# A change to a kernel

A Trainium2 kernel in raw Bass. Each change is traced through the code before it is run; then its result is given, and at the end why.

## The inputs

From the reference program:

~~~python
kernel_name = 'mk_decoder_postln_d2_seqx_r4_54d250'
~~~

The reference program's inputs, by name, type and shape:

~~~text
x: float32 [4, 1024, 256]
ctx_768: float32 [4, 77, 192]
L0_attn_w_attn: float32 [256, 768]
L0_attn_b_attn: float32 [768]
L0_attn_la_attn: float32 [256, 16]
L0_attn_lb_attn: float32 [16, 768]
L0_attn_w_proj: float32 [256, 256]
L0_attn_b_proj: float32 [256]
L0_attn_la_proj: float32 [256, 16]
L0_attn_lb_proj: float32 [16, 256]
L0_attn_kv_scale: float32 []
L0_attn_kv_zero_point: float32 []
L0_xattn_Wq: float32 [256, 256]
L0_xattn_bq: float32 [256]
L0_xattn_Wk: float32 [192, 256]
L0_xattn_bk: float32 [256]
L0_xattn_Wv: float32 [192, 256]
L0_xattn_bv: float32 [256]
L0_xattn_Wo: float32 [256, 256]
L0_xattn_bo: float32 [256]
L0_ffn_w1: float32 [1024, 256]
L0_ffn_conv_w: float32 [1024, 1, 3]
L0_ffn_conv_b: float32 [1024]
L0_ffn_w2: float32 [256, 1024]
L1_attn_A: float32 [64]
L1_attn_B_w: float32 [64, 256]
L1_attn_B_b: float32 [64]
L1_attn_C_w: float32 [256, 64]
L1_attn_C_b: float32 [256]
L1_attn_D_w: float32 [256, 256]
L1_attn_D_b: float32 [256]
L1_xattn_Wq: float32 [256, 1024]
L1_xattn_Wk: float32 [192, 1024]
L1_xattn_Wv: float32 [192, 1024]
L1_xattn_Wo: float32 [1024, 256]
L1_xattn_bo: float32 [256]
L1_ffn_ln1_g: float32 [256]
L1_ffn_ln1_b: float32 [256]
L1_ffn_w1: float32 [1024, 256]
L1_ffn_b1: float32 [1024]
L1_ffn_ln2_g: float32 [1024]
L1_ffn_ln2_b: float32 [1024]
L1_ffn_w2: float32 [256, 1024]
L1_ffn_b2: float32 [256]
~~~

## The kernel

This version passes the check below. Parts that the changes do not touch are left out, as marked.

~~~python
from contextlib import ExitStack
import numpy as np
import concourse.bass as bass
from concourse import mybir
from concourse.alu_op_type import AluOpType as ALU
F32 = mybir.dt.float32
BF16 = mybir.dt.bfloat16
ACT = mybir.ActivationFunctionType
AX = mybir.AxisListType
B, S, D = 4, 1024, 256
P = 128
NT = B * S // P
NC = S // P
KD = D // P
H0, DH0 = 16, 16
NCTX, DC = 77, 192
HID = 1024
KH = HID // P
# ... lines 19 to 21 left out
SC = H0 * NCTX
VR, VN = 112, SC // 112
BANK = 512
# ... lines 25 to 30 left out
class Stage:
    def __init__(self, nc, name):
        self.nc, self.name, self.held = nc, name, []
    def sems(self, names):
        got = [self.nc.alloc_semaphore(f"{self.name}_{n}") for n in names.split()]
        self.held += got
        return got
    def slots(self, name, n):
        return self.sems(" ".join(f"{name}{u}" for u in range(n)))
    def end(self):
        self.nc.all_engine_barrier()
        self.nc.clear_and_free_semaphores(self.held)
        self.nc.all_engine_barrier()
def decoder(nc, A, out):
    V, G, C, T, SP = nc.vector, nc.gpsimd, nc.scalar, nc.tensor, nc.sync
    top = ExitStack()
    def sb(ctx, name, shape, dt=F32):
        return ctx.enter_context(nc.sbuf_tensor(name, shape, dt))
    def ring(ctx, name, n, shape, dt=F32):
        return [sb(ctx, f"{name}{u}", shape, dt) for u in range(n)]
    PS = top.enter_context(nc.psum_tensor("PS", [P, 8 * BANK], F32))
    def bank(i, n=1):
        return PS[:, i * BANK:(i + n) * BANK]
    X = sb(top, "X", [P, NT, D])
    ident = sb(top, "ident", [P, P])
# ... lines 56 to 61 left out
        at = (i % B) * S + (i // B) * P
        return slice(at, at + P)
    def row(name):
        return A[name].partition_broadcast(P)
# ... lines 66 to 70 left out
    class Norm:
        def __init__(self, st, ctx, name, width, n=4):
            self.n, self.k, self.w = n, -(-width // BANK), min(BANK, width)
            self.six = ring(ctx, f"{name}_six", n, [P, 2, 6])
            self.mv, self.ve = ring(ctx, f"{name}_mv", n, [P, 2]), ring(ctx, f"{name}_ve", n, [P, 1])
            self.rs = ring(ctx, f"{name}_rs", n, [P, 1])
            self.stats_done, self.aggr_done, self.ve_done, self.rstd_done = st.sems(
                f"{name}_stats {name}_aggr {name}_ve {name}_rstd")
# ... lines 79 to 96 left out
    class Quant:
        def __init__(self, st, ctx, name, n=4):
            self.n = n
            self.amax, self.qs = ring(ctx, f"{name}_amax", n, [P, 1]), ring(ctx, f"{name}_qs", n, [P, 1])
            self.max_done, self.level_done, self.inv_done, self.scaled_done = st.sems(
                f"{name}_max {name}_level {name}_inv {name}_scaled")
# ... lines 103 to 118 left out
    st = Stage(nc, "init")
    i_zero, i_ident = st.sems("zero ident")
    def pool_init():
        G.memset(ident[:, :], 0.0).then_inc(i_zero, 1)
        G.wait_ge(i_zero, 1)
        G.affine_select(out=ident[:, :], in_=ident[:, :], compare_op=ALU.not_equal, fill=1.0,
                        base=0, pattern=[[-1, P]], channel_multiplier=1).then_inc(i_ident, 1)
# ... lines 126 to 144 left out
    def project_qkv():
        ctx, st = ExitStack(), Stage(nc, "qkv")
        w = sb(ctx, "wqkv", [P, KD, 3 * D])
        bqk, bv = sb(ctx, "bqk", [P, 4]), sb(ctx, "bv", [P, D])
# ... lines 149 to 163 left out
        def sp():
# ... lines 165 to 308 left out
    def self_attention():
        ctx, st = ExitStack(), Stage(nc, "attn")
# ... lines 311 to 313 left out
        nm, n1 = ring(ctx, "nm", 2, [P, 2, NC]), ring(ctx, "n1", 2, [P, 2, NC])
# ... lines 315 to 323 left out
        ROWS = [(0, 0, 1, 0), (1, 0, 2, 1), (2, 0, 3, 2), (3, 0, 4, 3), (4, 0, 4, 4), (4, 4, 1, 8),
# ... lines 325 to 327 left out
        NR, NK = len(ROWS), len(KEYS)
# ... lines 329 to 341 left out
        def sp():
            def load(i):
# ... lines 344 to 348 left out
                for e in range(2):
                    for j in range(3):
                        rows, of = slice(64 * e + 16 * j, 64 * e + 16 * j + 16), slice(r0 + 16 * e, r0 + 16 * e + 16)
# ... lines 352 to 365 left out
        def pe():
# ... lines 367 to 369 left out
            def maxima(c):
# ... lines 371 to 377 left out
                if i < PAIRS:
                    if n == 0:
                        T.wait_ge(pair_in[i % R], 16 * 12 * (i // R + 1))
                    qt, k0, w, _ = ROWS[n]
                    for e in range(2):
                        u, rows = row_unit(c, e), slice(64 * e, 64 * e + 48)
# ... lines 384 to 386 left out
            def by_key(n, pr):
# ... lines 388 to 395 left out
                for at, (kt, q0, w) in zip(cols, KEYS[k]):
                    for e in range(2):
                        if at == 0 and u0 + e >= 3:
                            T.wait_ge(e_done, u0 + e - 2)
                        rows = slice(64 * e, 64 * e + 51)
# ... lines 401 to 409 left out
            def weighted(n, half):
                q, k, at = n // NK, n % NK, 0
# ... lines 412 to 457 left out
        def dve():
# ... lines 459 to 461 left out
            def maxima(c):
# ... lines 463 to 469 left out
                if i < PAIRS:
                    qt, k0, w, slot = ROWS[n]
# ... lines 472 to 484 left out
            def outputs(q, half):
# ... lines 486 to 490 left out
                rows = X[:, :, :].rearrange("p (c b) d -> p b c d", b=B)[:, b, 4 * half:4 * half + 4, 64 * g:64 * g + 64]
# ... lines 492 to 529 left out
        def pool():
            G.memset(maskw[:, :], 0.0).then_inc(m_zero, 1)
            G.wait_ge(m_zero, 1)
            G.affine_select(out=maskw[:, BANK - P:], in_=maskw[:, BANK - P:], compare_op=ALU.is_ge, fill=NEG,
                            base=0, pattern=[[-1, P]], channel_multiplier=1).then_inc(m_made, 1)
            G.memset(maskf[:, :], 0.0).then_inc(m_zero, 1)
            G.wait_ge(m_zero, 2)
            G.affine_select(out=maskf[:, :], in_=maskf[:, :], compare_op=ALU.is_ge, fill=NEG,
                            base=0, pattern=[[1, P]], channel_multiplier=-1).then_inc(m_made, 1)
# ... lines 539 to 567 left out
    class Ternary:
        def __init__(self, ctx, name, dram, rows, cols):
            self.name, self.dram, self.rows, self.cols = name, dram, rows, cols
            self.wT = sb(ctx, name, [P, cols // P, rows], BF16)
            self.scale = sb(ctx, name + "_scale", [P, 1])
        def host(self, st, ctx, first, raw, rounded, behind=None):
# ... lines 574 to 581 left out
        def sp(self):
            if self.behind:
                SP.wait_ge(self.behind.wb_done, 2)
            SP.dma_start(self.raw[:, :].rearrange("p (k n) -> p k n", n=self.cols),
                         self.dram.rearrange("(k p) n -> p k n", p=P)).then_inc(self.w_in, 16)
        def dve(self, s):
            k = s - self.first
            if k == 0:
                V.wait_ge(self.w_in, 16)
                V.tensor_reduce(self.part[:, :], self.raw[:, :], AX.X, ALU.add, apply_absolute_value=True).then_inc(self.summed, 1)
            if k == 2:
                V.wait_ge(self.copied, 1)
                V.tensor_scalar(self.scale[:, :], self.sum[:, :], 1.0 / (self.rows * self.cols), 1e-5, ALU.mult, ALU.max).then_inc(self.scaled, 1)
                V.wait_ge(self.scaled, 1)
                V.reciprocal(self.inv[:, :], self.scale[:, :]).then_inc(self.inv_done, 1)
# ... lines 597 to 609 left out
        def pe(self, s):
            k = s - self.first
            if k == 1:
                T.wait_ge(self.summed, 1)
                T.matmul(bank(3)[:, 0:1], ones[:, :], self.part[:, :], start=True, stop=True).then_inc(self.turned, 1)
            if 10 <= k < 14:
                T.wait_ge(self.wb_done, 2)
                tb, kr = bank(3)[:, 0:D].bitcast(BF16), self.rows // P
                for i in range(4):
                    c, r = divmod(4 * (k - 10) + i, kr)
                    last = T.transpose(tb[:, i * P:(i + 1) * P], self.wb[:, r * self.cols + c * P:r * self.cols + (c + 1) * P], identb[:, :])
                last.then_inc(self.turned, 1)
# ... lines 622 to 627 left out
        def act(self, s):
            k = s - self.first
            if k == 1:
                C.wait_ge(self.turned, 1)
                C.copy(self.sum[:, :], bank(3)[:, 0:1]).then_inc(self.copied, 1)
            if 10 <= k < 14:
                C.wait_ge(self.turned, k - 8)
                C.copy(self.wT[:, :, :].rearrange("p a b -> p (a b)")[:, (k - 10) * BANK:(k - 9) * BANK],
                       bank(3)[:, 0:D].bitcast(BF16)).then_inc(self.copied, 1)
    class Recurrence:
        def __init__(self, ctx):
            self.BU = self.ST = sb(ctx, "ST", [P, 2, S])
            self.aexp, self.bb = sb(ctx, "aexp", [P, 1]), sb(ctx, "bb", [P, 1])
            self.BwT, self.CwT = sb(ctx, "BwT", [P, KD, STATE]), sb(ctx, "CwT", [P, D])
            self.DwT, self.cd = sb(ctx, "DwT", [P, KD, D]), sb(ctx, "cd", [P, D])
            self.zero = sb(ctx, "zero", [P, 1])
            self.st, self.t = Stage(nc, "rec"), 0
            self.fed, self.step = self.st.sems("fed step")
        def act_states(self, n):
            for t in range(self.t, min(S, self.t + n)):
                if t % P == 0:
                    C.wait_ge(self.fed, B * (t // P) + B)
                for m in range(2):
                    if t:
                        C.wait_ge(self.step, 2 * t - 1 + m)
                    C.activation(self.ST[:, m, t:t + 1], self.ST[:, m, t - 1:t] if t else self.zero[:, :], ACT.Tanh,
                                 bias=self.BU[:, m, t:t + 1], scale=self.aexp[:, :]).then_inc(self.step, 1)
# ... lines 655 to 660 left out
        def sp(self):
            for h in range(2):
                rows = slice(64 * h, 64 * h + 64)
                SP.dma_start(self.aexp[rows, :], A["L1_attn_A"].rearrange("(n a) -> n a", a=1)).then_inc(self.w_in, 16)
                SP.dma_start(self.bb[rows, :], A["L1_attn_B_b"].rearrange("(n a) -> n a", a=1)).then_inc(self.w_in, 16)
                SP.dma_start(self.cwt[:, :, h, :], A["L1_attn_C_w"].rearrange("(k p) n -> p k n", p=P)).then_inc(self.w_in, 16)
            SP.dma_start(self.bw[:, :], A["L1_attn_B_w"]).then_inc(self.w_in, 16)
            SP.dma_start(self.dw[:, :, :], A["L1_attn_D_w"].rearrange("(k p) n -> p k n", p=P)).then_inc(self.w_in, 16)
            SP.dma_start(self.cd[:, :], row("L1_attn_C_b")).then_inc(self.w_in, 16)
            SP.dma_start(self.db[:, :], row("L1_attn_D_b")).then_inc(self.w_in, 16)
        def dve(self, s):
            if s == self.first:
                V.memset(self.zero[:, :], 0.0)
                V.wait_ge(self.w_in, 160)
                V.tensor_add(self.cd[:, :], self.cd[:, :], self.db[:, :])
        def pe(self, s):
            k, to = s - self.first, bank(3)[:, 0:D]
            if 0 <= k < 4:
                T.wait_ge(self.w_in, 160)
                for i in range(KD):
                    if k == 0:
                        last = T.transpose(to[:, i * STATE:(i + 1) * STATE], self.bw[:, i * P:(i + 1) * P], ident[0:STATE, 0:STATE])
                    elif k == 1:
                        last = T.transpose(to[:, i * P:(i + 1) * P], self.cwt[:, i, :, :].rearrange("p a n -> p (a n)"), ident[:, :])
                    else:
                        last = T.transpose(to[:, i * P:(i + 1) * P], self.dw[:, i, (k - 2) * P:(k - 1) * P], ident[:, :])
                last.then_inc(self.turned, 1)
# ... lines 688 to 690 left out
        def act(self, s):
            k, of = s - self.first, bank(3)[:, 0:D]
            if 0 <= k < 4:
                C.wait_ge(self.turned, k + 1)
                if k == 0:
                    C.activation(self.aexp[:, :], self.aexp[:, :], ACT.Exp)
                    C.copy(self.BwT[:, :, :], of[:, 0:P].rearrange("p (k n) -> p k n", k=KD)).then_inc(self.copied, 1)
                elif k == 1:
                    C.copy(self.CwT[:, :], of).then_inc(self.copied, 1)
                else:
                    C.copy(self.DwT[:, k - 2, :], of).then_inc(self.copied, 1)
    class Cross:
        def __init__(self, layer):
# ... lines 704 to 711 left out
            L, nblk = self.L, self.nblk
            self.bo, self.hm, self.bcol = sb(ph, L + "bo", [P, D]), sb(ph, L + "hm", [P, self.hb]), sb(ph, L + "bcol", [P, 3, nblk])
            if self.narrow:
                self.KX = sb(ph, L + "KX", [P, nblk, B, self.wdt])
                self.VB = sb(ph, L + "VB", [VR, len(self.meets), B, P])
                self.wq = sb(ph, L + "wq", [P, KD, self.inner])
                self.wo = sb(ph, L + "wo", [P, nblk, D])
# ... lines 719 to 721 left out
        def prepare(self, act_more):
            self.act_more = act_more
            pre = ExitStack()
            self.ctxT = sb(pre, self.L + "ctxT", [P, 2, B * NCTX])
            self.kT = sb(pre, self.L + "kT", [P, self.nblk, B * NCTX])
            if not self.narrow:
                self.wo = sb(pre, self.L + "wo", [P, self.nblk, D])
            self.keys()
            self.values()
            pre.close()
# ... lines 732 to 737 left out
        def keys(self):
            L, nblk, hb, wdt, dh, narrow = self.L, self.nblk, self.hb, self.wdt, self.dh, self.narrow
            inner, hm, bcol, ctxT, kT = self.inner, self.hm, self.bcol, self.ctxT, self.kT
            st, pre = Stage(nc, L + "keys"), ExitStack()
            ctx_s, wk = sb(pre, L + "ctx", [NCTX, B, DC]), sb(pre, L + "wk", [P, 2, inner])
            if narrow:
                wq = self.wq
            else:
                wq = sb(pre, L + "wq", [P, KD, inner])
                wqT, KXs = sb(pre, L + "wqT", [P, KD, inner]), ring(pre, L + "KXs", 2, [P, nblk, wdt])
            cw = ((0, P), (1, DC - P))
            ctx_in, w_in, k_in = st.sems("ctx_in w_in k_in")
            zeroed, hm_step, turned, ctxT_done, proj, proj_done = st.sems("zeroed hm turned ctxT proj proj_done")
            wq_tr, wqT0, wqT1, kx_done, m_mm, m_copy0, m_copy1 = st.sems("wq_tr wqT0 wqT1 kx m_mm m_copy0 m_copy1")
            loads = 5 if narrow else 2
            def sp():
                SP.dma_start(ctx_s[:, :, :], A["ctx_768"].rearrange("b k c -> k b c")).then_inc(ctx_in, 16)
                for k, n in cw:
                    SP.dma_start(wk[0:n, k, :], A[L + "Wk"][k * P:k * P + n, :]).then_inc(k_in, 16)
                if narrow:
                    with nc.allow_non_contiguous_dma("three bias vectors"):
                        for i, n in enumerate(("bq", "bk", "bv")):
                            SP.dma_start(bcol[:, i, :], A[L + n].rearrange("(k p) -> p k", p=P)).then_inc(k_in, 16)
                SP.dma_start(wq[:, :, :], A[L + "Wq"].rearrange("(k p) n -> p k n", p=P)).then_inc(w_in, 16)
                SP.dma_start(self.wo[:, :, :], A[L + "Wo"].rearrange("(k p) n -> p k n", p=P)).then_inc(w_in, 16)
                SP.dma_start(self.bo[:, :], row(L + "bo")).then_inc(w_in, 16)
                SP.wait_ge(w_in, 48)
            def pool():
                G.memset(hm[:, :], 1.0).then_inc(hm_step, 1)
                G.wait_ge(hm_step, 1)
                G.affine_select(out=hm[:, :], in_=hm[:, :], compare_op=ALU.is_ge, fill=0.0, base=0,
                                pattern=[[-dh, hb]], channel_multiplier=1).then_inc(hm_step, 1)
                G.wait_ge(hm_step, 2)
                G.affine_select(out=hm[:, :], in_=hm[:, :], compare_op=ALU.is_ge, fill=0.0,
                                base=dh - 1, pattern=[[dh, hb]], channel_multiplier=-1).then_inc(hm_step, 1)
            def pe():
                T.wait_ge(ctx_in, 16)
# ... lines 775 to 778 left out
                last.then_inc(turned, 1)
                T.wait_ge(ctxT_done, 2)
                T.wait_ge(k_in, 16 * loads)
# ... lines 782 to 786 left out
                if not narrow:
                    T.wait_ge(proj_done, nblk)
                    T.wait_ge(w_in, 48)
# ... lines 790 to 795 left out
                    for b in range(B):
                        T.wait_ge(kx_done, b + 1)
                        for k in range(KD):
                            if b >= 1:
                                T.wait_ge((m_copy0, m_copy1)[k], b)
                            for j in range(nblk):
                                at = (4 * k + j // 3) * BANK + (j % 3) * wdt
                                last = T.matmul(PS[:, at:at + wdt], wqT[:, k, j * P:(j + 1) * P], KXs[b % 2][:, j, :], start=True, stop=True)
                            last.then_inc(m_mm, 1)
            def spread(copy, b, k):
                copy(self.M[:, k, b, 0:6 * wdt].rearrange("p (a n) -> p a n", a=2),
                     bank(4 * k, 2).rearrange("p (a n) -> p a n", a=2)[:, :, 0:3 * wdt])
                return copy(self.M[:, k, b, 6 * wdt:], bank(4 * k + 2)[:, 0:2 * wdt])
            def dve():
                if not narrow:
                    V.memset(bcol[:, :, :], 0.0).then_inc(zeroed, 1)
                    V.wait_ge(zeroed, 1)
                for j in range(nblk):
                    V.wait_ge(proj, j + 1)
                    V.tensor_scalar(kT[:, j, :], bank(j)[:, 0:B * NCTX], bcol[:, 1, j:j + 1],
                                    float(dh) ** -0.5, ALU.add, ALU.mult).then_inc(proj_done, 1)
                V.wait_ge(proj_done, nblk)
                V.wait_ge(hm_step, 3)
                if narrow:
                    for b in range(B):
                        self.expand(self.KX[:, :, b, :], b, 0, nblk)
                else:
                    self.expand(KXs[0][:, :, :], 0, 0, nblk).then_inc(kx_done, 1)
# ... lines 824 to 827 left out
                    for b in range(B):
                        if b + 1 < B:
                            if b >= 1:
                                V.wait_ge(m_mm, 2 * b)
                            self.expand(KXs[(b + 1) % 2][:, :, :], b + 1, 0, nblk).then_inc(kx_done, 1)
# ... lines 833 to 836 left out
            def act():
                for k, n in cw:
                    C.wait_ge(turned, 1)
                    C.copy(ctxT[0:n, k, :], bank(k)[0:n, 0:B * NCTX]).then_inc(ctxT_done, 1)
                self.act_more(60)
            sp()
# ... lines 843 to 846 left out
            st.end()
            pre.close()
        def values(self):
            L, nblk, wdt, narrow, inner, meets, ctxT, kT, wo = (
                self.L, self.nblk, self.wdt, self.narrow, self.inner, self.meets, self.ctxT, self.kT, self.wo)
            st, pre = Stage(nc, L + "values"), ExitStack()
            wv = sb(pre, L + "wv", [P, 2, inner])
            cw = ((0, P), (1, DC - P))
            halves = []
            for h in range(2):
                mine = [(n, i, j) for n, (i, j) in enumerate(meets) if 6 * h <= i < 6 * h + 6]
                j0, k = mine[0][2], mine[-1][2] + 1 - mine[0][2]
                halves.append((mine, j0, k, sb(pre, f"{L}VX{h}", [P, k * (k + 1) * wdt])))
            v_in, zeroed, proj, proj_done, vx_done, v_mm, v_copy0, v_copy1 = st.sems(
                "v_in zeroed proj proj_done vx v_mm v_copy0 v_copy1")
            def sp():
                for k, n in cw:
                    SP.dma_start(wv[0:n, k, :], A[L + "Wv"][k * P:k * P + n, :]).then_inc(v_in, 16)
            def pe():
                T.wait_ge(v_in, 32)
                for j in range(nblk):
                    for k, n in cw:
                        last = T.matmul(bank(j)[:, 0:B * NCTX], wv[0:n, k, j * P:(j + 1) * P], ctxT[0:n, k, :],
                                        start=k == 0, stop=k == 1)
                    last.then_inc(proj, 1)
                T.wait_ge(proj_done, nblk)
                for b in range(B):
                    for h in range(2):
                        mine, j0, k, vx = halves[h]
                        VX3 = vx[:, 0:k * k * wdt].rearrange("p (j n) -> p j n", n=k * wdt)
                        T.wait_ge(vx_done, 2 * b + h + 1)
                        if b >= 1:
                            T.wait_ge((v_copy0, v_copy1)[h], b)
                        if narrow:
                            for at, (n, i, j) in enumerate(mine):
                                col = 4 * h * BANK + at * P
                                last = T.transpose(PS[0:VR, col:col + P],
                                                   VX3[:, j - j0, i * VR - j0 * wdt:(i + 1) * VR - j0 * wdt], ident[:, :])
                        else:
                            for i in sorted({i for _, i, _ in mine}):
                                js = [j for _, a, j in mine if a == i]
                                col = 4 * h * BANK + (i - 6 * h) * D
                                for j in js:
                                    last = T.matmul(PS[0:VR, col:col + D],
                                                    VX3[:, j - j0, i * VR - j0 * wdt:(i + 1) * VR - j0 * wdt], wo[:, j, :],
                                                    start=j == js[0], stop=j == js[-1])
                        last.then_inc(v_mm, 1)
            def collect(copy, b, h):
                mine = halves[h][0]
                first, n, w_ = (mine[0][0], len(mine), P) if narrow else (6 * h, min(6, VN - 6 * h), D)
                dst = self.VB if narrow else self.VW
                return copy(dst[:, first:first + n, b, :],
                            PS[0:VR, 4 * h * BANK:4 * h * BANK + n * w_].rearrange("p (a b) -> p a b", b=w_))
            def dve():
                for *_, vx in halves:
                    last = V.memset(vx[:, :], 0.0)
                last.then_inc(zeroed, 1)
                V.wait_ge(zeroed, 1)
                for j in range(nblk):
                    V.wait_ge(proj, j + 1)
                    V.tensor_scalar(kT[:, j, :], bank(j)[:, 0:B * NCTX], self.bcol[:, 2, j:j + 1], None, ALU.add).then_inc(proj_done, 1)
                V.wait_ge(proj_done, nblk)
                for b in range(B):
                    for h in range(2):
                        mine, j0, k, vx = halves[h]
                        if b >= 1:
                            V.wait_ge(v_mm, 2 * b + h - 1)
                        blocks = vx[:, :].rearrange("p (j n) -> p j n", n=(k + 1) * wdt)[:, :, 0:wdt]
                        self.expand(blocks, b, j0, j0 + k).then_inc(vx_done, 1)
# ... lines 916 to 919 left out
                        collect(V.tensor_copy, b, 1).then_inc(v_copy1, 1)
            def act():
                if narrow:
                    for b in range(B):
                        C.wait_ge(v_mm, 2 * b + 2)
                        collect(C.copy, b, 1).then_inc(v_copy1, 1)
                self.act_more(60)
            sp()
            pe()
            dve()
# ... lines 930 to 946 stand in the diff
            "d_tr d_xT d_q d_qT d_xb d_sc d_clip d_mx d_sub d_exp d_den d_rden d_p d_ptr d_pT")
        d_o, d_aT, d_mm, d_y, d_xn = st.sems("d_o d_aT d_mm d_y d_xn")
        e_xq, e_ds, e_tr, e_bc, e_xqT, e_rsb, e_zero = st.sems("e_xq e_ds e_tr e_bc e_xqT e_rsb e_zero")
        nC, nD, qE = Norm(st, ctx, "nC", D), Norm(st, ctx, "nD", D), Quant(st, ctx, "qE")
        LAST = NT + 9
        raw, rounded = sb(ctx, "f_raw", [P, KH * D]), sb(ctx, "f_rounded", [P, KH * D], BF16)
        w1.host(st, ctx, 2, raw, rounded)
        w2.host(st, ctx, 17, raw, rounded, w1)
        R.host(st, ctx, 32)
        def by_head(a):
            return a.rearrange("p (h k) -> p h k", h=H0)
        def over_keys(a):
            return a[:, :].unsqueeze(2).broadcast_to([P, H0, NCTX])
        def on(i):
            return 0 <= i < NT
        def sp():
            w1.sp()
            R.sp()
            for i in range(NT):
                if i == 16:
                    w2.sp()
# ... lines 968 to 973 stand in the diff
                e, c, sc, f, o, p = j - 9, j - 1, j - 4, j - 3, j - 6, j - 5
                if on(e):
                    T.wait_ge(e_xq, e + 1)
                    T.wait_ge(d_qT, min(f, NT))
                    if e >= 1:
                        T.wait_ge(e_rsb, e)
                    transposes(eq[e % 2], tb, KD).then_inc(e_tr, 1)
                    T.wait_ge(e_ds, e + 1)
                    T.matmul(bank(3)[:, 0:P], dsc[e % 2][:, :], ident[:, :], start=True, stop=True).then_inc(e_bc, 1)
                if on(c):
                    if c >= 6:
                        T.wait_ge(d_y, c - 5)
                    elif c >= 1:
                        T.wait_ge(c_y, c)
                    transposes(X[:, c, :], bank(7), KD).then_inc(c_tr, 1)
                if on(sc):
# ... lines 990 to 1002 stand in the diff
                if f >= 1:
                    T.wait_ge(d_qT, min(f, NT))
                w1.pe(j)
                w2.pe(j)
                R.pe(j)
                if on(c):
                    T.wait_ge(c_oT, c + 1)
                    for k in range(KD):
                        last = T.matmul(bank(7)[:, 0:D], oT[c % 2][:, k * P:(k + 1) * P], wp[:, k, :], start=k == 0, stop=k == KD - 1)
# ... lines 1012 to 1015 left out
                if on(f):
                    T.wait_ge(c_xn, f + 1)
                    if f >= 1:
                        T.wait_ge(d_qT, f)
                    if e >= 0:
                        T.wait_ge(e_rsb, e + 1)
                    transposes(X[:, f, :], bank(3), KD).then_inc(d_tr, 1)
                if on(o):
                    T.wait_ge(d_pT, o + 1)
                    if on(c):
                        T.wait_ge(c_y, c + 1)
# ... lines 1027 to 1036 stand in the diff
                    for q in range(nblk):
                        for k in range(KD):
                            last = T.matmul(bank(3)[:, q * P:(q + 1) * P], x.wq[:, k, q * P:(q + 1) * P],
                                            xT[f % 2][:, k * P:(k + 1) * P], start=k == 0, stop=k == KD - 1)
                    last.then_inc(d_q, 1)
                if on(o):
                    T.wait_ge(d_aT, o + 1)
                    for q in range(nblk):
                        last = T.matmul(bank(7)[:, 0:D], aT[o % 2][:, q * P:(q + 1) * P], x.wo[:, q, :], start=q == 0, stop=q == nblk - 1)
                    last.then_inc(d_mm, 1)
                if on(p):
# ... lines 1048 to 1050 left out
                    for i in range(VN):
                        last = T.transpose(PS[0:VR, 4 * BANK + i * P:4 * BANK + (i + 1) * P], s[p % 4][:, i * VR:(i + 1) * VR], ident[:, :])
                    last.then_inc(d_ptr, 1)
        def dve():
            V.memset(XQ[:, :, :, 0:W:W - 1], 0.0)
            V.memset(RS[:, :, 0:W:W - 1], 0.0)
            for j in range(LAST + 1):
                p, sc, c, q, o = j - 5, j - 4, j - 1, j - 8, j - 6
                if on(p):
                    V.wait_ge(d_exp, p + 1)
                    V.tensor_reduce(den[p % 4][:, :], by_head(s[p % 4][:, :]), AX.X, ALU.add).then_inc(d_den, 1)
                    V.wait_ge(d_den, p + 1)
                    V.reciprocal(den[p % 4][:, :], den[p % 4][:, :]).then_inc(d_rden, 1)
                if on(sc):
# ... lines 1065 to 1071 stand in the diff
                    V.tensor_add(cx[c % 2][:, :], bank(7)[:, 0:D], cx[c % 2][:, :]).then_inc(c_y, 1)
                if on(sc):
                    V.wait_ge(d_clip, sc + 1)
                    V.tensor_reduce(mx[sc % 4][:, :], by_head(s[sc % 4][:, :]), AX.X, ALU.max).then_inc(d_mx, 1)
                    V.wait_ge(d_mx, sc + 1)
                    V.tensor_sub(by_head(s[sc % 4][:, :]), by_head(s[sc % 4][:, :]), over_keys(mx[sc % 4])).then_inc(d_sub, 1)
                if on(c):
                    V.wait_ge(c_y, c + 1)
                    nC.dve_stats(c, cx[c % 2])
                    nC.dve_moments(c)
                if on(q):
                    V.wait_ge(d_xn, q + 1)
                    qE.dve_max(q, X[:, q, :])
                    qE.dve_level(q)
                if on(c):
                    nC.dve_apply(c, X[:, c, :], cx[c % 2][:, :]).then_inc(c_xn, 1)
                if on(q):
                    qE.dve_inverse(q)
                    qE.dve_scale(q, et[q % 2][:, :], X[:, q, :])
# ... lines 1091 to 1094 left out
                    V.tensor_copy(dsc[q % 2][:, :], qE.amax[q % 4][:, :].broadcast_to([P, P])).then_inc(e_ds, 1)
                if on(o):
# ... lines 1097 to 1102 left out
                    nD.dve_apply(o, X[:, o, :], xb[o % 4][:, :]).then_inc(d_xn, 1)
# ... lines 1104 to 1106 left out
        def act():
            tb = bank(3)[:, D:2 * D].bitcast(BF16)
            for j in range(LAST + 1):
                e, c, sc, f, o, p = j - 9, j - 1, j - 4, j - 3, j - 6, j - 5
                if on(e):
                    at = (e // B) * P + 1
                    C.wait_ge(e_bc, e + 1)
                    C.copy(XQ[:, :, e % B, at:at + P], tb[:, 0:D].rearrange("p (k n) -> p k n", k=KD)).then_inc(e_xqT, 1)
                    C.copy(RS[:, e % B, at:at + P], bank(3)[:, 0:P]).then_inc(e_rsb, 1)
                if on(c):
                    C.wait_ge(c_tr, c + 1)
                    C.copy(oT[c % 2][:, :], bank(7)[:, 0:D]).then_inc(c_oT, 1)
# ... lines 1119 to 1121 left out
                if on(f):
                    C.wait_ge(d_tr, f + 1)
                    C.copy(xT[f % 2][:, :], bank(3)[:, 0:D]).then_inc(d_xT, 1)
                if on(o):
                    C.wait_ge(d_o, o + 1)
                    C.copy(aT[o % 2][:, :], bank(7)[:, 0:D]).then_inc(d_aT, 1)
                if on(f):
# ... lines 1129 to 1131 left out
                    for q in range(nblk):
                        last = C.activation(qT[f % 2][:, q * P:(q + 1) * P], bank(3)[:, q * P:(q + 1) * P], ACT.Identity,
                                            bias=bcol[:, 0, q:q + 1], scale=1.0)
                    last.then_inc(d_qT, 1)
                if on(sc):
                    C.wait_ge(d_sub, sc + 1)
                    C.activation(s[sc % 4][:, :], s[sc % 4][:, :], ACT.Exp).then_inc(d_exp, 1)
                if on(p):
# ... lines 1140 to 1142 left out
                    C.copy(pT[p % 2][:, :], PS[0:VR, 4 * BANK:4 * BANK + VN * P]).then_inc(d_pT, 1)
        def pool():
            for j in range(LAST + 1):
                p, c, a, f, o = j - 5, j - 1, j, j - 3, j - 6
                if on(p):
                    G.wait_ge(d_rden, p + 1)
                    G.tensor_tensor(by_head(s[p % 4][:, :]), by_head(s[p % 4][:, :]), over_keys(den[p % 4]), ALU.mult).then_inc(d_p, 1)
                if on(a):
                    G.wait_ge(x_in[a % 2], landed(a, 2))
                    G.tensor_tensor(cx[a % 2][:, :], cx[a % 2][:, :], bp[:, :], ALU.add).then_inc(c_xb, 1)
                if on(c):
                    nC.pool_rstd(c)
                if on(f):
# ... lines 1156 to 1158 left out
                    G.tensor_tensor(xb[f % 4][:, :], X[:, f, :], bo[:, :], ALU.add).then_inc(d_xb, 1)
# ... lines 1160 to 1163 left out
        sp()
# ... lines 1165 to 1168 left out
        st.end()
        ctx.close()
    def ffn0_and_recurrence(R, XQ, RS, w1, w2):
        ctx, st = ExitStack(), Stage(nc, "ffn0")
        cw, cb = sb(ctx, "f_cw", [P, KH, 3]), sb(ctx, "f_cb", [P, KH])
        HW = P + 2
        h, c0, g = ring(ctx, "f_h", 3, [P, KH, HW]), ring(ctx, "f_c0", 2, [P, KH, P]), ring(ctx, "f_g", 2, [P, KH, P])
        tmp, hq, hqT = ring(ctx, "f_tmp", 2, [P, HID]), ring(ctx, "f_hq", 2, [P, HID], BF16), ring(ctx, "f_hqT", 2, [P, HID], BF16)
        y, xT, ds = ring(ctx, "f_y", 2, [P, D]), ring(ctx, "f_xT", 2, [P, D]), ring(ctx, "f_ds", 4, [P, 1])
        conv_in, conv_ready, f_mm, f_h, f_cm, f_cC, f_cL, f_cR, f_silu = st.sems(
            "conv_in conv_ready mm h cm cC cL cR silu")
        f_gtr, f_hq, f_ds, f_hqtr, f_hqT, f_mm2, f_y, f_xn, f_xtr, f_xT, f_bmm = st.sems(
# ... lines 1181 to 1184 left out
        def sp():
            with nc.allow_non_contiguous_dma("convolution weights"):
                SP.dma_start(cw[:, :, :], A["L0_ffn_conv_w"].rearrange("(j p) a k -> p j (a k)", p=P)).then_inc(conv_in, 16)
                SP.dma_start(cb[:, :], A["L0_ffn_conv_b"].rearrange("(j p) -> p j", p=P)).then_inc(conv_in, 16)
        def rows(i):
            return slice(64 * (i % 2), 64 * (i % 2) + 64)
        def pe():
            for j in range(NT + 4):
# ... lines 1193 to 1210 left out
                if on(a):
                    if a >= 1:
                        T.wait_ge(f_h, a)
                    for q in range(KH):
                        at = (q // 3) * BANK + (q % 3) * HW
# ... lines 1216 to 1219 left out
                if on(d):
# ... lines 1221 to 1223 left out
                    transposes(X[:, d, :], bank(3), KD).then_inc(f_xtr, 1)
# ... lines 1225 to 1229 left out
        def dve():
            V.wait_ge(conv_in, 32)
            V.tensor_scalar(cw[:, :, :], cw[:, :, :], w1.scale[:, :], None, ALU.mult).then_inc(conv_ready, 1)
# ... lines 1233 to 1238 left out
            for j in range(NT + 4):
# ... lines 1240 to 1248 left out
                if on(b):
# ... lines 1250 to 1252 left out
                    tap(b, 0, c0, g).then_inc(f_cL, 1)
                if on(d):
                    V.wait_ge(f_mm2, d + 1)
                    V.scalar_tensor_tensor(y[d % 2][:, :], bank(7)[:, 0:D], ds[d % 4][:, :], X[:, d, :], ALU.mult, ALU.add).then_inc(f_y, 1)
# ... lines 1257 to 1294 left out
        def act():
            for j in range(NT + 4):
                b = j - 2
                if j >= 8:
                    R.act_states(9)
                if on(b):
                    C.wait_ge(f_cR, b + 1)
                    C.activation(g[b % 2][:, :, :], g[b % 2][:, :, :], ACT.Silu).then_inc(f_silu, 1)
                if j >= 8:
                    R.act_states(9)
# ... lines 1305 to 1325 left out
    def cross_layer1(R, w1, w2):
        x = Cross(1)
        x.prepare(R.act_states)
        ctx, st = x.ctx, Stage(nc, "cross1")
        bo = x.bo
# ... lines 1331 to 1333 left out
        pT = ring(ctx, "l_pT", 2, [VR, VN * P])
# ... lines 1335 to 1348 left out
        def sp():
            w1.sp()
            w2.sp()
        def pe():
            for j in range(LAST + 1):
                c, sc, f, o, p = j - 1, j - 4, j - 3, j - 6, j - 5
# ... lines 1355 to 1360 left out
                if on(sc):
# ... lines 1362 to 1364 left out
                    for c0 in range(0, SC, BANK):
                        end = min(c0 + BANK, SC)
# ... lines 1367 to 1370 left out
                if on(c):
                    T.wait_ge(i_xT, c + 1)
                    rows = slice(64 * (c % 2), 64 * (c % 2) + 64)
# ... lines 1374 to 1406 left out
        def dve():
            for j in range(LAST + 1):
                p, sc, c, o = j - 5, j - 4, j - 1, j - 6
# ... lines 1410 to 1440 left out
        def act():
            for j in range(LAST + 1):
                c, sc, f, p = j - 1, j - 4, j - 3, j - 5
# ... lines 1444 to 1494 left out
    def ffn1(w1, w2):
        ctx, st = ExitStack(), Stage(nc, "ffn1")
        g1_, b1_ = sb(ctx, "j_g1", [P, D]), sb(ctx, "j_b1", [P, D])
        g2_, b2_ = sb(ctx, "j_g2", [P, HID]), sb(ctx, "j_b2", [P, HID])
        bh, bo = sb(ctx, "j_bh", [P, HID]), sb(ctx, "j_bo", [P, D])
# ... lines 1500 to 1515 left out
        def sp():
            for d, n in ((g1_, "ln1_g"), (b1_, "ln1_b"), (g2_, "ln2_g"), (b2_, "ln2_b"), (bh, "b1"), (bo, "b2")):
                SP.dma_start(d[:, :], row("L1_ffn_" + n)).then_inc(vec_in, 16)
            for i in range(NT):
                SP.wait_ge(n_xn, i + 1)
                SP.dma_start(out_rows[tokens(i), :], xn[i % 4][:, :]).then_inc(out_st[i % 4], 16)
            for u in range(4):
                SP.wait_ge(out_st[u], 16 * (NT // 4))
# ... lines 1524 to 1699 left out
~~~

## The check

Each version is built for the chip and then run in the instruction-level simulator with its race detector on. The run must end, and the outputs must be finite and agree with the reference within bounds. A version can fail by a data race, a semaphore race, a deadlock, NaN or inf, wrong values, a read of memory that it has not written, or a refusal by the build. The simulator fills memory that was never written with NaN and refuses most reads of bytes that still belong to an earlier tile.

## Change 1, to the kernel above

~~~diff
--- before.py
+++ after.py
@@ -930,17 +930,139 @@
             act()
             st.end()
             pre.close()
+    class PairedCross:
+        PLACE = {0: 0, 1: 1, 6: 2, 2: 3, 3: 4, 7: 5, 4: 6, 5: 7}
+        def __init__(self):
+            self.ctx = ph = ExitStack()
+            self.L, self.nblk, self.wdt = "L0_xattn_", KD, 2 * NCTX
+            self.pairs = [(q, g) for q in range(KD) for g in range(4)]
+            self.start = {pair: self.PLACE[4 * pair[0] + pair[1]] * self.wdt for pair in self.pairs}
+            self.meets = [(i, q, g) for g in range(4) for q in range(KD) for i in range(VN)
+                          if self.start[q, g] < (i + 1) * VR and self.start[q, g] + self.wdt > i * VR]
+            self.of_g = [[n for n, m in enumerate(self.meets) if m[2] == g] for g in range(4)]
+            L, nm = self.L, len(self.meets)
+            self.bo, self.bcol = sb(ph, L + "bo", [P, D]), sb(ph, L + "bcol", [P, 3, KD])
+            self.KX, self.VB = sb(ph, L + "KX", [P, KD, B, 4 * NCTX]), sb(ph, L + "VB", [VR, nm, B, 32])
+            self.wq, self.wo = sb(ph, L + "wq", [P, KD, D]), sb(ph, L + "wo", [P, KD, D])
+        def prepare(self):
+            L, wdt, bcol, KX, VB, meets = self.L, self.wdt, self.bcol, self.KX, self.VB, self.meets
+            st, pre = Stage(nc, L + "pre"), ExitStack()
+            ctx_s, ctxT = sb(pre, L + "ctx", [NCTX, B, DC]), sb(pre, L + "ctxT", [P, 2, B * NCTX])
+            wk, wv = sb(pre, L + "wk", [P, 2, D]), sb(pre, L + "wv", [P, 2, D])
+            kT, vT = sb(pre, L + "kT", [P, KD, B * NCTX]), sb(pre, L + "vT", [P, KD, B * NCTX])
+            hm, two, four = sb(pre, L + "hm", [P, 8]), sb(pre, L + "two", [P, 2]), sb(pre, L + "four", [P, 4])
+            VX = ring(pre, L + "VX", 2, [P, KD, VR + wdt + VR])
+            cw, TURNED = ((0, P), (1, DC - P)), ((0, 1, 6, 7), (2, 3, 4, 5))
+            ctx_in, k_in, v_in, w_in, hm_step, of_done, turned, ctxT_done = st.sems("ctx_in k_in v_in w_in hm of turned ctxT")
+            k_proj, k_done, v_proj, v_done, zeroed, vx_done, v_tr, v_copy = st.sems("k_proj k_done v_proj v_done zeroed vx v_tr v_copy")
+            def sp():
+                SP.dma_start(ctx_s[:, :, :], A["ctx_768"].rearrange("b k c -> k b c")).then_inc(ctx_in, 16)
+                for k, n in cw:
+                    SP.dma_start(wk[0:n, k, :], A[L + "Wk"][k * P:k * P + n, :]).then_inc(k_in, 16)
+                for k, n in cw:
+                    SP.dma_start(wv[0:n, k, :], A[L + "Wv"][k * P:k * P + n, :]).then_inc(v_in, 16)
+                with nc.allow_non_contiguous_dma("three bias vectors"):
+                    for i, n in enumerate(("bq", "bk", "bv")):
+                        SP.dma_start(bcol[:, i, :], A[L + n].rearrange("(k p) -> p k", p=P)).then_inc(w_in, 16)
+                SP.dma_start(self.wq[:, :, :], A[L + "Wq"].rearrange("(k p) n -> p k n", p=P)).then_inc(w_in, 16)
+                SP.dma_start(self.wo[:, :, :], A[L + "Wo"].rearrange("(k p) n -> p k n", p=P)).then_inc(w_in, 16)
+                SP.dma_start(self.bo[:, :], row(L + "bo")).then_inc(w_in, 16)
+                SP.wait_ge(w_in, 96)
+            def pool():
+                G.memset(hm[:, :], 1.0).then_inc(hm_step, 1)
+                G.wait_ge(hm_step, 1)
+                G.affine_select(out=hm[:, :], in_=hm[:, :], compare_op=ALU.is_ge, fill=0.0, base=0,
+                                pattern=[[-16, 8]], channel_multiplier=1).then_inc(hm_step, 1)
+                G.wait_ge(hm_step, 2)
+                G.affine_select(out=hm[:, :], in_=hm[:, :], compare_op=ALU.is_ge, fill=0.0,
+                                base=15, pattern=[[16, 8]], channel_multiplier=-1).then_inc(hm_step, 1)
+            def pe():
+                T.wait_ge(ctx_in, 16)
+                for k, n in cw:
+                    for b in range(B):
+                        last = T.transpose(bank(k)[0:n, b * NCTX:(b + 1) * NCTX], ctx_s[:, b, k * P:k * P + n],
+                                           ident[0:NCTX, 0:NCTX])
+                last.then_inc(turned, 1)
+                T.wait_ge(ctxT_done, 2)
+                for w_, landed_, b0, done in ((wv, v_in, 4, v_proj), (wk, k_in, 2, k_proj)):
+                    T.wait_ge(landed_, 32)
+                    for j in range(KD):
+                        for k, n in cw:
+                            last = T.matmul(bank(b0 + j)[:, 0:B * NCTX], w_[0:n, k, j * P:(j + 1) * P], ctxT[0:n, k, :],
+                                            start=k == 0, stop=k == 1)
+                        last.then_inc(done, 1)
+                for b in range(B):
+                    T.wait_ge(vx_done, b + 1)
+                    if b == 1:
+                        T.wait_ge(k_done, KD)
+                    if b >= 2:
+                        T.wait_ge(v_copy, 4 * (b - 1))
+                    for k in range(5):
+                        for g in range(4):
+                            if k < len(self.of_g[g]):
+                                i, q, _ = meets[self.of_g[g][k]]
+                                rows, c0 = slice(32 * g, 32 * g + 32), VR + i * VR - self.start[q, g]
+                                last = T.transpose(bank(TURNED[b % 2][g])[0:VR, 32 * k:32 * k + 32], VX[b % 2][rows, q, c0:c0 + VR],
+                                                   ident[rows, rows])
+                                if k == len(self.of_g[g]) - 1:
+                                    last.then_inc(v_tr, 1)
+            def apart(dst, src, b, of, n):
+                return V.tensor_mul(dst.rearrange("p q (e k) -> p q e k", e=n),
+                                    src[:, :, b * NCTX:(b + 1) * NCTX].unsqueeze(2).broadcast_to([P, KD, n, NCTX]),
+                                    of[:, :].unsqueeze(1).unsqueeze(3).broadcast_to([P, KD, n, NCTX]))
+            def dve():
+                for u in range(2):
+                    V.memset(VX[u][:, :, :], 0.0).then_inc(zeroed, 1)
+                V.wait_ge(hm_step, 3)
+                V.tensor_reduce(two[:, :], hm[:, :].rearrange("p (g e) -> p e g", e=2), AX.X, ALU.add).then_inc(of_done, 1)
+                V.tensor_reduce(four[:, :], hm[:, :].rearrange("p (g e) -> p e g", e=4), AX.X, ALU.add).then_inc(of_done, 1)
+                V.wait_ge(w_in, 96)
+                for j in range(KD):
+                    V.wait_ge(v_proj, j + 1)
+                    V.tensor_scalar(vT[:, j, :], bank(4 + j)[:, 0:B * NCTX], bcol[:, 2, j:j + 1], None, ALU.add).then_inc(v_done, 1)
+                V.wait_ge(zeroed, 2)
+                V.wait_ge(of_done, 2)
+                V.wait_ge(v_done, KD)
+                for b in range(2):
+                    apart(VX[b][:, :, VR:VR + wdt], vT, b, two, 2).then_inc(vx_done, 1)
+                for j in range(KD):
+                    V.wait_ge(k_proj, j + 1)
+                    V.tensor_scalar(kT[:, j, :], bank(2 + j)[:, 0:B * NCTX], bcol[:, 1, j:j + 1], 0.25, ALU.add, ALU.mult).then_inc(k_done, 1)
+                V.wait_ge(k_done, KD)
+                for b in range(2, B):
+                    apart(KX[:, :, b - 2, :], kT, b - 2, four, 4)
+                    V.wait_ge(v_tr, 4 * (b - 1))
+                    apart(VX[b % 2][:, :, VR:VR + wdt], vT, b, two, 2).then_inc(vx_done, 1)
+                for b in range(2, B):
+                    apart(KX[:, :, b, :], kT, b, four, 4)
+            def act():
+                for k, n in cw:
+                    C.wait_ge(turned, 1)
+                    C.copy(ctxT[0:n, k, :], bank(k)[0:n, 0:B * NCTX]).then_inc(ctxT_done, 1)
+                for b in range(B):
+                    C.wait_ge(v_tr, 4 * (b + 1))
+                    for g in range(4):
+                        n0, n = self.of_g[g][0], len(self.of_g[g])
+                        C.copy(VB[:, n0:n0 + n, b, :], bank(TURNED[b % 2][g])[0:VR, 0:32 * n].rearrange("p (n d) -> p n d", d=32)).then_inc(v_copy, 1)
+            sp()
+            pool()
+            pe()
+            dve()
+            act()
+            st.end()
+            pre.close()
     def cross_layer0(XQ, RS, w1, w2, R):
-        x = Cross(0)
-        x.prepare(lambda n: None)
+        x = PairedCross()
+        x.prepare()
         ctx, st = x.ctx, Stage(nc, "cross0")
-        wdt, nblk, bo, bcol = x.wdt, x.nblk, x.bo, x.bcol
+        nblk, bo, bcol = x.nblk, x.bo, x.bcol
         cx, oT = ring(ctx, "cx", 2, [P, D]), ring(ctx, "c_oT", 2, [P, D])
         xT, qT, aT = ring(ctx, "d_xT", 2, [P, D]), ring(ctx, "d_qT", 2, [P, D]), ring(ctx, "d_aT", 2, [P, D])
         xb, s = ring(ctx, "d_xb", 4, [P, D]), ring(ctx, "d_s", 4, [P, SC])
         mx, den = ring(ctx, "d_mx", 4, [P, H0]), ring(ctx, "d_den", 4, [P, H0])
         pT = ring(ctx, "d_pT", 2, [VR, VN * P])
         et, eq, dsc = ring(ctx, "e_t", 2, [P, D]), ring(ctx, "e_xq", 2, [P, D], BF16), ring(ctx, "e_dsc", 2, [P, P])
+        d_first, = st.sems("d_first")
         x_in = st.slots("x_in", 2)
         c_tr, c_oT, c_mm, c_xb, c_y, c_xn = st.sems("c_tr c_oT c_mm c_xb c_y c_xn")
         d_tr, d_xT, d_q, d_qT, d_xb, d_sc, d_clip, d_mx, d_sub, d_exp, d_den, d_rden, d_p, d_ptr, d_pT = st.sems(
@@ -968,6 +1090,7 @@
                 if i >= 2:
                     SP.wait_ge(c_xn, i - 1)
                 SP.dma_start(cx[i % 2][:, :], x_rows[tokens(i), :]).then_inc(x_in[i % 2], 16)
+        SCORES = [(0, 0, 308, 0, 0), (BANK, 0, 308, 0, 1), (2 * BANK, 0, 308, 1, 0), (BANK + 308, 154, 154, 1, 1), (308, 0, 154, 1, 1)]
         def pe():
             tb = bank(3)[:, D:2 * D].bitcast(BF16)
             for j in range(LAST + 1):
@@ -990,13 +1113,14 @@
                     T.wait_ge(d_qT, sc + 1)
                     if sc >= 1:
                         T.wait_ge(d_clip, sc)
-                    for c0 in range(0, SC, BANK):
-                        end = min(c0 + BANK, SC)
-                        for q in range(nblk):
-                            a, z = max(c0, q * wdt), min(end, (q + 1) * wdt)
-                            if a < z:
-                                last = T.matmul(PS[:, a:z], qT[sc % 2][:, q * P:(q + 1) * P],
-                                                x.KX[:, q, sc % B, a - q * wdt:z - q * wdt], start=True, stop=True)
+                    for at, k0, n, q, g in SCORES:
+                        rows = slice(64 * g, 64 * g + 64)
+                        if (at, q) == (308, 1):
+                            T.wait_ge(d_first, sc + 1)
+                        last = T.matmul(PS[:, at:at + n], qT[sc % 2][rows, q * P:(q + 1) * P], x.KX[rows, q, sc % B, k0:k0 + n],
+                                        start=True, stop=True)
+                        if at == 0:
+                            last.then_inc(d_first, 1)
                     last.then_inc(d_sc, 1)
                 if e >= 0:
                     T.wait_ge(e_rsb, min(e + 1, NT))
@@ -1027,10 +1151,13 @@
                     else:
                         T.wait_ge(d_y, o)
                     for q in range(nblk):
-                        of_q = [(n, i) for n, (i, jj) in enumerate(x.meets) if jj == q]
-                        for n, i in of_q:
-                            last = T.matmul(bank(7)[:, q * P:(q + 1) * P], x.VB[:, n, o % B, :],
-                                            pT[o % 2][:, i * P:(i + 1) * P], start=n == of_q[0][0], stop=n == of_q[-1][0])
+                        of_g = [[(n, i) for n, (i, *pair) in enumerate(x.meets) if pair == [q, g]] for g in range(4)]
+                        for k in range(3):
+                            for g in range(4):
+                                if k < len(of_g[g]):
+                                    n, i = of_g[g][k]
+                                    last = T.matmul(bank(7)[32 * g:32 * g + 32, q * P:(q + 1) * P], x.VB[:, n, o % B, :],
+                                                    pT[o % 2][:, i * P:(i + 1) * P], start=k == 0, stop=k == len(of_g[g]) - 1)
                     last.then_inc(d_o, 1)
                 if on(f):
                     T.wait_ge(d_xT, f + 1)
@@ -1065,7 +1192,9 @@
                     V.wait_ge(d_sc, sc + 1)
                     if sc >= 4:
                         V.wait_ge(d_ptr, sc - 3)
-                    V.tensor_scalar(s[sc % 4][:, :], PS[:, 0:SC], 1e4, -1e4, ALU.min, ALU.max).then_inc(d_clip, 1)
+                    V.tensor_scalar(s[sc % 4][:, 0:924].rearrange("p (a n) -> p a n", a=2), bank(0, 2).rearrange("p (a n) -> p a n", a=2)[:, :, 0:462],
+                                    1e4, -1e4, ALU.min, ALU.max)
+                    V.tensor_scalar(s[sc % 4][:, 924:SC], bank(2)[:, 0:308], 1e4, -1e4, ALU.min, ALU.max).then_inc(d_clip, 1)
                 if on(c):
                     V.wait_ge(c_mm, c + 1)
                     V.wait_ge(c_xb, c + 1)
~~~

### Trace

1. Hunks in order.
 - Hunk 1a adds `PairedCross`: `KX`, `VB`, `wq`, `wo`, `bo`, `bcol`, scratch `VX`, `kT`, `vT`, `hm`, `two`, `four`, a new stage, and all eight PSUM banks.
 - Hunk 1b makes `cross_layer0` use it, drops `wdt` and adds `d_first`.
 - Hunk 2 adds `SCORES`, five score matmuls' placement.
 - Hunk 3 issues them into banks 0 to 2, with a `d_first` wait.
 - Hunk 4 writes the weighted values into `bank(7)` in 32-partition strips.
 - Hunk 5 splits the clip on VectorE in two.

2. Placement. `wdt` is 154 and `start` is 154·PLACE. Pairs 0,1,6,2,3,7,4,5 start at 0,154,308,462,616,770,924,1078; the end is 1232 = `SC`. Blocks of 112 met per place: {0,1}, {1,2}, {2,3,4}, {4,5}, {5,6}, {6,7,8}, {8,9}, {9,10}. That is 18 meets. At most 3 per pair, so `range(3)` covers them. `of_g` sizes: g=0 has 2+2, g=1 has 2+2, g=2 has 2+3, g=3 has 2+3, so `range(5)` covers them. g is the outermost loop of `meets`, so each `of_g[g]` is contiguous and `n0:n0 + n` is right.

3. Semaphore totals on loads. `ctx_in` gets 16, `k_in` 32, `v_in` 32, and `w_in` gets three biases plus `wq`, `wo`, `bo`: 6·16 = 96, matching both waits. Partial values are never used. Every load is waited for by PE or SP before `st.end()`.

4. Masks. `hm[p,h]` is 1 for p in 16h..16h+15, each step waiting on the one before. `"p (g e) -> p e g"` with e=2 sums over g, so `two[p,e]` marks head parity and `four[p,e]` marks head mod 4. `V.wait_ge(hm_step, 3)` precedes the reads and `V.wait_ge(of_done, 2)` precedes the use. `apart` has three free dimensions (q, e, key) on each operand, all in SBUF, starting at partition 0. The Trainium skill's scalar-operand page gives this instruction three 3-D patterns, which these fill exactly.

5. `VX` bounds. Width is 112+154+112 = 378. `c0 = VR + i * VR - start`. For place 2, i=2: 112+224−308 = 28; i=4: 112+448−308 = 252, ending at 364. The meet conditions bound c0 strictly above 0 and below 266. Outside 112..266 the memset zero remains, since `apart` writes only `VR:VR + wdt`. The memset is finished before `apart` by `V.wait_ge(zeroed, 2)`.

6. PSUM in `prepare`. Context transposes use banks 0,1; `T.wait_ge(ctxT_done, 2)` closes them. V projection fills 4,5, K projection 2,3. Trip b=0 waits `vx_done` 1, issued after DVE has read 4,5, and writes 0,1,6,7. Trip b=1 waits `vx_done` 2 and `k_done` 2, so 2 to 5 are free of readers. Trips 2 and 3 wait `v_copy` 4 and 8, covering ACT's reads of trips 0 and 1. ACT's wait 4(b+1) is met by the last g=3 transpose at k=4; matmuls complete in program order per the TensorE page.

7. Do transposes from different row tiles meet in one bank? Rows start at 32g, four row tiles. The PSUM page says two row tiles may not write one bank together. `TURNED[b % 2][g]` gives each g its own bank, and the same g returns to the same bank two trips later. No meeting.

8. Are operands at partition 96 legal? `VX[..][rows]` and `ident[rows, rows]` both start at 32g, and the output starts at 0. The Trainium skill's TensorE page lists 0/32/64/96 as starts. Output `[112, 32]` matches `in.T`. The builder's own checks are not shown, so a small doubt stays.

9. Reuse of `VX` on DVE. At b=2, `V.wait_ge(v_tr, 4)`, at b=3, 8: trips 0 and 1 have been read. Cycle check: `v_tr` 4 needs only `vx_done` 1; trip 1 needs `k_done`, which DVE issues before its b=2 wait. No cycle. `KX` is filled for b=0,1 in that loop and 2,3 after it. `VB` gets n 0..17 for all four b. `st.end()` follows.

10. Scores. `SCORES` entry (0,0,308,0,0) is heads 0 to 3, pairs 0 and 1. (308,0,154,1,1) uses rows 64..127 of q=1, e=0,1, pair 6, place 308. Bank 1 holds pairs 2,3, then pair 7 at 308, whose s position is 462+308 = 770. Bank 2 holds pairs 4,5. All agree with `start`. Every output stays inside one bank: 462 is the highest column. A 64-row contraction only includes that group's heads, and `four` separates them.

11. Row tiles here. Bank 1 gets only rows 64..127 and bank 2 only rows 0..63. Bank 0 gets both: the first from rows 0..63, the fifth from 64..127. `T.wait_ge(d_first, sc + 1)` stands directly before the fifth, and `d_first` rises once per sc on the at=0 matmul itself. For sc=0 the wait is 1, for sc=15 it is 16, for sc=31 it is 32. The next sc waits `d_clip`. `start=True` in the fifth clears bits, not data, and nothing accumulates in these banks.

12. Clip. The first instruction reads columns 0..461 of banks 0 and 1 into s 0..923, the second reads 308 columns of bank 2 into 924..1231. Only the second increments `d_clip`. Is the first then covered? VectorE is strict FIFO, and the VectorE page has the next op start only after the pipe empties; the second's completion follows the first's. The consumer waits `d_clip` sc+1, so its semaphore count is unchanged. All columns read were written by the five matmuls.

13. Softmax and transposes. `by_head` cuts s into 77-wide pieces; two heads lie in each 154 slot, so permuted order is consistent across `mx`, `den` and division. `pT` blocks of 112 follow the same order.

14. Weighted values. For q=1, g=2: blocks 2,3,4, k=0 starts and k=2 stops; for g=0 k=1 stops. Groups interleave over g, but each g owns quadrant 32g..32g+31 of bank 7, and the PSUM page calls groups in different quadrants independent. q=1 starts after q=0 ended, in other columns. The contraction starts at partition 0 for all, so these are column tiles only, which may share a bank. Feature row 32g+d of block q is what `wo[:, q]` expects. The last matmul, g=3 k=2, carries `d_o` and completes last.

15. Space and names. KX falls from 2·4·616·4 to 2·4·308·4 bytes, VB to 18·4·32·4; VX takes 6,048 bytes. Growth is not a concern. Printed uses of `wdt` in `cross_layer0` are all replaced; left-out lines cannot be checked.

16. Weighing. The riskiest access is the fifth score matmul sharing bank 0 with another row tile; `T.wait_ge(d_first, sc + 1)` closes it. Next is the start at partition 96, legal by the TensorE page. No fault was found in data, order or counts, so the forecast is a pass, with a builder refusal as the main remaining doubt.

Verdict before the run: it passes the check (chance of passing: 80 in 100).

### Result

The version passed the check. It also gave the right result on a Trainium2 chip.

## Why change 1 passed

A near version failed with a data race:

~~~text
PsumBankConflict: PSUM bank conflict (core 0): PE WRITE(PS) and the earlier PE WRITE(PS) both use PSUM bank 0, partitions 0-31, and nothing orders them: the earlier instruction is PE instruction #3708 and engine PE is only synchronized with PE instructions through #3702. PSUM collision: two Tensor Engine matmuls from different row tiles (stationary operands at SBUF partitions 0 and 32, tiling mode 32x128) write the same PSUM bank quadrant (partitions 0-111 and 0-111) without ordering. The PE array runs different row tiles of one tiling mode concurrently; on trn2 this is NRT error 1004 (PSUM_COLLISION) at 4 or more fp32 columns per matmul and silently wrong sums at 1-2 columns.
[cut]
~~~

From that version to this one (the hunks that bear on the fault; 4 others are left out):

~~~diff
--- before.py
+++ after.py
@@ -932,13 +932,16 @@
             pre.close()
     class PairedCross:
+        PLACE = {0: 0, 1: 1, 6: 2, 2: 3, 3: 4, 7: 5, 4: 6, 5: 7}
         def __init__(self):
             self.ctx = ph = ExitStack()
             self.L, self.nblk, self.wdt = "L0_xattn_", KD, 2 * NCTX
             self.pairs = [(q, g) for q in range(KD) for g in range(4)]
-            self.meets = [(i, q, g) for q, g in self.pairs for i in range(VN)
-                          if (4 * q + g) * self.wdt < (i + 1) * VR and (4 * q + g + 1) * self.wdt > i * VR]
+            self.start = {pair: self.PLACE[4 * pair[0] + pair[1]] * self.wdt for pair in self.pairs}
+            self.meets = [(i, q, g) for g in range(4) for q in range(KD) for i in range(VN)
+                          if self.start[q, g] < (i + 1) * VR and self.start[q, g] + self.wdt > i * VR]
+            self.of_g = [[n for n, m in enumerate(self.meets) if m[2] == g] for g in range(4)]
             L, nm = self.L, len(self.meets)
             self.bo, self.bcol = sb(ph, L + "bo", [P, D]), sb(ph, L + "bcol", [P, 3, KD])
-            self.KX, self.VB = sb(ph, L + "KX", [P, KD, B, self.wdt]), sb(ph, L + "VB", [VR, nm, B, 32])
+            self.KX, self.VB = sb(ph, L + "KX", [P, KD, B, 4 * NCTX]), sb(ph, L + "VB", [VR, nm, B, 32])
             self.wq, self.wo = sb(ph, L + "wq", [P, KD, D]), sb(ph, L + "wo", [P, KD, D])
         def prepare(self):
@@ -948,8 +951,8 @@
             wk, wv = sb(pre, L + "wk", [P, 2, D]), sb(pre, L + "wv", [P, 2, D])
             kT, vT = sb(pre, L + "kT", [P, KD, B * NCTX]), sb(pre, L + "vT", [P, KD, B * NCTX])
-            hm, odd = sb(pre, L + "hm", [P, 8]), sb(pre, L + "odd", [P, 2])
+            hm, two, four = sb(pre, L + "hm", [P, 8]), sb(pre, L + "two", [P, 2]), sb(pre, L + "four", [P, 4])
             VX = ring(pre, L + "VX", 2, [P, KD, VR + wdt + VR])
-            cw = ((0, P), (1, DC - P))
-            ctx_in, k_in, v_in, w_in, hm_step, odd_done, turned, ctxT_done = st.sems("ctx_in k_in v_in w_in hm odd turned ctxT")
+            cw, TURNED = ((0, P), (1, DC - P)), ((0, 1, 6, 7), (2, 3, 4, 5))
+            ctx_in, k_in, v_in, w_in, hm_step, of_done, turned, ctxT_done = st.sems("ctx_in k_in v_in w_in hm of turned ctxT")
             k_proj, k_done, v_proj, v_done, zeroed, vx_done, v_tr, v_copy = st.sems("k_proj k_done v_proj v_done zeroed vx v_tr v_copy")
             def sp():
@@ -991,19 +994,27 @@
                 for b in range(B):
                     T.wait_ge(vx_done, b + 1)
+                    if b == 1:
+                        T.wait_ge(k_done, KD)
                     if b >= 2:
-                        T.wait_ge(v_copy, b - 1)
-                    for n, (i, q, g) in enumerate(meets):
-                        rows, c0, at = slice(32 * g, 32 * g + 32), VR + i * VR - (4 * q + g) * wdt, b % 2 * 6 * BANK + n * 32
-                        last = T.transpose(PS[0:VR, at:at + 32], VX[b % 2][rows, q, c0:c0 + VR], ident[rows, rows])
-                    last.then_inc(v_tr, 1)
-            def paired(dst, src, b):
-                return V.tensor_mul(dst.rearrange("p q (e k) -> p q e k", e=2),
-                                    src[:, :, b * NCTX:(b + 1) * NCTX].unsqueeze(2).broadcast_to([P, KD, 2, NCTX]),
-                                    odd[:, :].unsqueeze(1).unsqueeze(3).broadcast_to([P, KD, 2, NCTX]))
+                        T.wait_ge(v_copy, 4 * (b - 1))
+                    for k in range(5):
+                        for g in range(4):
+                            if k < len(self.of_g[g]):
+                                i, q, _ = meets[self.of_g[g][k]]
+                                rows, c0 = slice(32 * g, 32 * g + 32), VR + i * VR - self.start[q, g]
+                                last = T.transpose(bank(TURNED[b % 2][g])[0:VR, 32 * k:32 * k + 32], VX[b % 2][rows, q, c0:c0 + VR],
+                                                   ident[rows, rows])
+                                if k == len(self.of_g[g]) - 1:
+                                    last.then_inc(v_tr, 1)
+            def apart(dst, src, b, of, n):
+                return V.tensor_mul(dst.rearrange("p q (e k) -> p q e k", e=n),
+                                    src[:, :, b * NCTX:(b + 1) * NCTX].unsqueeze(2).broadcast_to([P, KD, n, NCTX]),
+                                    of[:, :].unsqueeze(1).unsqueeze(3).broadcast_to([P, KD, n, NCTX]))
             def dve():
                 for u in range(2):
                     V.memset(VX[u][:, :, :], 0.0).then_inc(zeroed, 1)
                 V.wait_ge(hm_step, 3)
-                V.tensor_reduce(odd[:, :], hm[:, :].rearrange("p (g e) -> p e g", e=2), AX.X, ALU.add).then_inc(odd_done, 1)
+                V.tensor_reduce(two[:, :], hm[:, :].rearrange("p (g e) -> p e g", e=2), AX.X, ALU.add).then_inc(of_done, 1)
+                V.tensor_reduce(four[:, :], hm[:, :].rearrange("p (g e) -> p e g", e=4), AX.X, ALU.add).then_inc(of_done, 1)
                 V.wait_ge(w_in, 96)
                 for j in range(KD):
@@ -1030,7 +1041,8 @@
                     C.copy(ctxT[0:n, k, :], bank(k)[0:n, 0:B * NCTX]).then_inc(ctxT_done, 1)
                 for b in range(B):
-                    C.wait_ge(v_tr, b + 1)
-                    at = b % 2 * 6 * BANK
-                    C.copy(VB[:, :, b, :], PS[0:VR, at:at + 32 * len(meets)].rearrange("p (n d) -> p n d", d=32)).then_inc(v_copy, 1)
+                    C.wait_ge(v_tr, 4 * (b + 1))
+                    for g in range(4):
+                        n0, n = self.of_g[g][0], len(self.of_g[g])
+                        C.copy(VB[:, n0:n0 + n, b, :], bank(TURNED[b % 2][g])[0:VR, 0:32 * n].rearrange("p (n d) -> p n d", d=32)).then_inc(v_copy, 1)
             sp()
             pool()
@@ -1051,4 +1063,5 @@
         pT = ring(ctx, "d_pT", 2, [VR, VN * P])
         et, eq, dsc = ring(ctx, "e_t", 2, [P, D]), ring(ctx, "e_xq", 2, [P, D], BF16), ring(ctx, "e_dsc", 2, [P, P])
+        d_first, = st.sems("d_first")
         x_in = st.slots("x_in", 2)
         c_tr, c_oT, c_mm, c_xb, c_y, c_xn = st.sems("c_tr c_oT c_mm c_xb c_y c_xn")
@@ -1078,5 +1091,5 @@
                     SP.wait_ge(c_xn, i - 1)
                 SP.dma_start(cx[i % 2][:, :], x_rows[tokens(i), :]).then_inc(x_in[i % 2], 16)
-        SCORES = [(0, 0), (5, BANK), (7, 2 * BANK), (2, 0), (4, BANK), (6, 2 * BANK), (1, 0), (3, BANK), (6, BANK), (3, 0)]
+        SCORES = [(0, 0, 308, 0, 0), (BANK, 0, 308, 0, 1), (2 * BANK, 0, 308, 1, 0), (BANK + 308, 154, 154, 1, 1), (308, 0, 154, 1, 1)]
         def pe():
             tb = bank(3)[:, D:2 * D].bitcast(BF16)
@@ -1101,9 +1114,12 @@
                     if sc >= 1:
                         T.wait_ge(d_clip, sc)
-                    for pr, c0 in SCORES:
-                        q, g = x.pairs[pr]
-                        a, z, rows = max(c0, pr * wdt), min(c0 + BANK, (pr + 1) * wdt), slice(32 * g, 32 * g + 32)
-                        last = T.matmul(PS[:, a:z], qT[sc % 2][rows, q * P:(q + 1) * P],
-                                        x.KX[rows, q, sc % B, a - pr * wdt:z - pr * wdt], start=True, stop=True)
+                    for at, k0, n, q, g in SCORES:
+                        rows = slice(64 * g, 64 * g + 64)
+                        if (at, q) == (308, 1):
+                            T.wait_ge(d_first, sc + 1)
+                        last = T.matmul(PS[:, at:at + n], qT[sc % 2][rows, q * P:(q + 1) * P], x.KX[rows, q, sc % B, k0:k0 + n],
+                                        start=True, stop=True)
+                        if at == 0:
+                            last.then_inc(d_first, 1)
                     last.then_inc(d_sc, 1)
                 if e >= 0:
~~~

The PSUM page's rule is that two TensorE writes from different row tiles of one tiling mode must not be in one bank quadrant unordered; the message says the same.

The near version sent every transpose of a trip to `PS[0:VR, at:at+32]` with `at = b % 2 * 6 * BANK + n * 32`. On even trips the first 16 of its 18 meets fell in bank 0, while `rows` moved on in steps of 32. The message fits those lines: bank 0, rows 0 and 32, mode 32x128, outputs on partitions 0-111. The score matmuls write all 128 partitions, so they are not the pair.

Here `bank(TURNED[b % 2][g])` gives each g its own bank in a trip, so one bank sees one row tile. `T.wait_ge(k_done, KD)` frees banks 2 and 3 for trip 1, and `T.wait_ge(v_copy, 4 * (b - 1))` orders reuse two trips later.

The scores could break likewise: the near `SCORES` put several 32-row tiles in each bank (how they would have fared was not run). Now groups are 64 rows. Banks 1 and 2 each get one row tile; bank 0 gets both, and `T.wait_ge(d_first, sc + 1)` orders the fifth matmul after the first.

The trace in hindsight. Step 7 decided it, for the transposes that broke in the near version; step 11 did the same for the scores. Step 12 is false in "the next op start only after the pipe empties": the VectorE page adds that a next op that is not held starts earlier, and that DRAIN is no data-visibility fence. These two clips share start quadrants, so nothing printed holds the second. The strict FIFO it also quotes is on the PSUM page. The run settles the doubt about partition 96 in step 8, and raises no objection to the single `d_clip` increment of step 12. Step 15 rested partly on left-out lines.

To carry over. When matmuls or transposes are packed into row tiles, list for each PSUM bank quadrant and tiling mode which stationary start partitions write it, and require one row tile for each, or a wait or an explicit drain between the writes.
